# A change to a kernel

A Trainium2 kernel in Tile for eight cores. Each change is traced through the code before it is run; then its result is given, and at the end why.

## The inputs

From the reference program:

~~~python
kernel_name = 'mk_seq_preln_d1_jaxref_r4_0d9228'
~~~

The reference program's inputs, by name, type and shape, before any split over the cores:

~~~text
L0_attn_x: bfloat16 [2, 2048, 256]
L0_attn_Wq: bfloat16 [256, 256]
L0_attn_bq: bfloat16 [256]
L0_attn_Wk: bfloat16 [256, 256]
L0_attn_bk: bfloat16 [256]
L0_attn_Wv: bfloat16 [256, 256]
L0_attn_bv: bfloat16 [256]
L0_attn_Wo: bfloat16 [256, 256]
L0_attn_bo: bfloat16 [256]
L0_attn_nrope_freq: bfloat16 [1]
L0_ffn_gate_w: bfloat16 [8, 256]
L0_ffn_w_up: bfloat16 [8, 768, 256]
L0_ffn_w_down: bfloat16 [8, 256, 384]
L0_ffn_sg_gate: bfloat16 [384, 256]
L0_ffn_sg_up: bfloat16 [384, 256]
L0_ffn_sg_down: bfloat16 [256, 384]
~~~

## The kernel

This version passes the check below.

~~~python
import math
import numpy as np
from concourse import mybir
from concourse.libnrt import (
    PhysicalAddress,
    get_dma_mask_from_physical,
    logical_to_physical_core_id,
)
import concourse.bass as bass
BF = mybir.dt.bfloat16
F32 = mybir.dt.float32
U32 = mybir.dt.uint32
AF = mybir.ActivationFunctionType
ALU = mybir.AluOpType
ET = mybir.EngineType
ALL8 = ("core_a", "core_b", "hbm")
GROUPS = [list(range(8))]
EPS = 1e-5
PI_LO = 3.1415925
def input_shard_spec():
    return {
        "L0_attn_x": ("core_a", ("core_b", "hbm"), None),
        "L0_ffn_w_up": (ALL8, None, None),
        "L0_ffn_w_down": (ALL8, None, None),
    }
def rank_address(arm, rank):
    logical = arm.logical - arm.logical % 8 + rank
    phys = logical_to_physical_core_id(logical, arm.node_id_4, trn_type="TRN2")
    return PhysicalAddress.from_phys(phys, node_id=arm.node_id_4)
def send_to(cc, arm, rank, out_ap, in_ap, sem):
    pa = rank_address(arm, rank)
    mask = get_dma_mask_from_physical(arm.pa.phys, pa.phys)
    cc.remote_dma(
        out_ap,
        in_ap,
        remote_sem=sem,
        pid=pa.pnc,
        routing_id=pa.rid,
        dma_engine_mask=mask,
    )
def arrivals_at(arm, rank, senders):
    me = rank_address(arm, rank)
    return sum(bin(get_dma_mask_from_physical(rank_address(arm, r).phys, me.phys)).count("1") for r in senders)
def kernel(tc, ins, outs):
    nc = tc.nc
    x_d = ins["L0_attn_x"]
    out = outs[0]
    part = np.arange(128)
    d = part % 64
    spatial = d >= 32
    j = (d - 32) % 16
    cols = np.zeros((128, 4), np.float32)
    cols[:, 0] = np.where(spatial, -j / 16.0, 0.0)
    cols[:, 1] = np.where(spatial, 2.0 * math.pi / 2047.0 * (1 - 3e-7), 0.0)
    cols[:, 2] = np.where(d < 48, 1.0, -1.0)
    cols[:, 3] = -math.pi / 2
    cols_d = nc.inline_tensor(cols, name="rope_cols")
    off_d = nc.inline_tensor(
        np.repeat(np.arange(4, dtype=np.float32)[:, None] * 512, 128, 1), name="rope_off")
    ident_d = nc.inline_tensor(np.eye(128).astype(mybir.dt.np(BF)), name="ident")
    with (
        tc.sbuf_pool(name="const", bufs=1) as cp,
        tc.sbuf_pool(name="work", bufs=1) as wp,
        tc.psum_pool(name="ps", bufs=1) as pp,
        tc.manual_schedule(engines={ET.PE, ET.Activation, ET.DVE}),
    ):
        def big(name, dt=F32):
            w = 512 if dt == F32 else 1024
            return pp.tile([128, 2, w], dt, name=name, tag="sc", bufs=3)
        def acc_tile(name, dt=F32):
            return pp.tile([128, 512 if dt == F32 else 1024], dt, name=name, tag="acc", bufs=2)
        x_sb = cp.tile([128, 4, 256], BF, name="x_sb")
        xr = x_d[0].rearrange("(a p) e -> p a e", p=128)
        freq = cp.tile([128, 1], BF, name="freq")
        rcol = cp.tile([128, 4], F32, name="rcol")
        ident = cp.tile([128, 128], BF, name="ident_b")
        wqk = cp.tile([128, 2, 2, 256], BF, name="wqk")
        wv = cp.tile([128, 2, 256], BF, name="wv")
        wo = cp.tile([128, 2, 256], BF, name="wo")
        brow = cp.tile([1, 2, 256], BF, name="brow")
        bvc = cp.tile([128, 2], BF, name="bvc")
        bob = cp.tile([128, 256], BF, name="bob")
        gate = cp.tile([8, 256], BF, name="gate")
        raw_up = cp.tile([128, 2, 6, 256], BF, name="raw_up")
        raw_dn = cp.tile([128, 2, 2, 384], BF, name="raw_dn")
        offc = cp.tile([128, 1], F32, name="offc")
        nc.sync.dma_start(out=x_sb[:, 0:2], in_=xr[:, 0:2])
        nc.scalar.dma_start(out=freq[:], in_=ins["L0_attn_nrope_freq"][None, :].to_broadcast([128, 1]))
        nc.sync.dma_start(out=x_sb[:, 2:4], in_=xr[:, 2:4])
        nc.scalar.dma_start(out=rcol[:], in_=cols_d[:, :])
        nc.scalar.dma_start(out=ident[:], in_=ident_d[:, :])
        def load_row(i, n):
            nc.sync.dma_start(out=brow[:, i], in_=ins[n][None, :])
        def load_kp(t, n):
            nc.sync.dma_start(out=t, in_=ins[n][:, :].rearrange("(k p) e -> p k e", p=128))
        load_kp(wqk[:, 0], "L0_attn_Wk")
        load_kp(wqk[:, 1], "L0_attn_Wq")
        load_row(0, "L0_attn_bk")
        load_row(1, "L0_attn_bq")
        load_kp(wv[:], "L0_attn_Wv")
        nc.sync.dma_start(out=raw_up[:, 0], in_=ins["L0_ffn_w_up"][0].rearrange("(f p) e -> p f e", p=128))
        nc.sync.dma_start(out=raw_dn[:, 0], in_=ins["L0_ffn_w_down"][0].rearrange("(k p) f -> p k f", p=128))
        nc.sync.dma_start(out=bvc[:], in_=ins["L0_attn_bv"][:].rearrange("(k p) -> p k", p=128))
        nc.sync.dma_start(out=raw_up[:, 1, 0:3], in_=ins["L0_ffn_sg_gate"][:, :].rearrange("(f p) e -> p f e", p=128))
        nc.sync.dma_start(out=raw_up[:, 1, 3:6], in_=ins["L0_ffn_sg_up"][:, :].rearrange("(f p) e -> p f e", p=128))
        nc.sync.dma_start(out=raw_dn[:, 1], in_=ins["L0_ffn_sg_down"][:, :].rearrange("(k p) f -> p k f", p=128))
        load_kp(wo[:], "L0_attn_Wo")
        nc.sync.dma_start(out=bob[:], in_=ins["L0_attn_bo"][None, :].to_broadcast([128, 256]))
        nc.sync.dma_start(out=gate[:], in_=ins["L0_ffn_gate_w"][:, :])
        ones = cp.tile([128, 512], BF, name="ones")
        nc.vector.memset(ones[:], 1.0)
        def warm(n):
            wt = acc_tile("warm")
            for _ in range(n):
                nc.tensor.matmul(wt[:], ones[:, 0:128], ones[:], start=True, stop=True)
        warm(11)
        nc.scalar.preload_act_table(AF.Silu)
        th = cp.tile([128, 1], F32, name="th")
        nc.scalar.activation(th[:], freq[:], AF.Tanh, scale=0.5)
        mhalf = cp.tile([128, 2], F32, name="mhalf")
        pos = cp.tile([128, 512], F32, name="pos")
        iota8 = cp.tile([128, 8], F32, name="iota8")
        def rstd_of(var_ap, n, name):
            ve = wp.tile([128, n], F32, name=name + "_ve", bufs=2)
            nc.vector.tensor_scalar(ve[:], var_ap, EPS, None, ALU.add)
            r = wp.tile([128, n], F32, name=name + "_r", bufs=2)
            nc.gpsimd.tensor_tensor(r[:], ve[:], mhalf[:, 0:n], ALU.pow)
            return r
        wsw = cp.tile([128, 2, 2, 256], BF, name="wsw")
        def swap_cols(src, dst, eng):
            s = src.rearrange("p (g t c) -> p g t c", t=2, c=16)
            t = dst.rearrange("p (g t c) -> p g t c", t=2, c=16)
            eng(t[:, :, 0], s[:, :, 1])
            eng(t[:, :, 1], s[:, :, 0])
        mv = cp.tile([128, 4, 2], F32, name="mv")
        xn = cp.tile([128, 4, 256], BF, name="xn")
        xnT = cp.tile([128, 2, 512], BF, name="xnT")
        u = cp.tile([128, 512], F32, name="u")
        ua = cp.tile([128, 512], F32, name="ua")
        sin_t = cp.tile([128, 512], BF, name="sin_t")
        cos_t = cp.tile([128, 512], BF, name="cos_t")
        swap_cols(wqk[:, 0].rearrange("p k e -> p (k e)"), wsw[:, 0].rearrange("p k e -> p (k e)"), nc.scalar.copy)
        rs = []
        bsw = cp.tile([1, 2, 256], BF, name="bsw")
        base = cp.tile([128, 1], F32, name="base")
        invf = cp.tile([128, 1], F32, name="invf")
        invs = cp.tile([128, 1], F32, name="invs")
        uoff = cp.tile([128, 1], F32, name="uoff")
        with tc.manual_schedule(engines={ET.Pool}):
            nc.gpsimd.memset(mhalf[:], -0.5)
            pid = nc.gpsimd.partition_id()
            nc.gpsimd.dma_start(out=offc[:], in_=off_d[bass.ds(pid % 4, 1), :].rearrange("a p -> p a"))
            nc.gpsimd.iota(pos[:], pattern=[[1, 512]], base=0, channel_multiplier=0, allow_small_or_imprecise_dtypes=True)
            for hh in range(2):
                sts = []
                for t in (hh * 2, hh * 2 + 1):
                    st = wp.tile([128, 6], F32, name="st", bufs=4)
                    nc.vector.bn_stats(st[:], x_sb[:, t])
                    sts.append(st)
                for t in (hh * 2, hh * 2 + 1):
                    nc.vector.bn_aggr(mv[:, t], sts[t % 2][:])
                rs.append(rstd_of(mv[:, hh * 2:hh * 2 + 2, 1], 2, "ln1"))
                if hh == 0:
                    nc.vector.tensor_scalar(base[:], th[:], 1700.0, 10000.0, ALU.mult, ALU.add)
                    nc.gpsimd.tensor_tensor(invf[:], base[:], rcol[:, 0:1], ALU.pow)
            nc.gpsimd.iota(iota8[:], pattern=[[1, 8]], base=0, channel_multiplier=0, allow_small_or_imprecise_dtypes=True)
            swap_cols(brow[:, 0:2].rearrange("p a e -> p (a e)"), bsw[:].rearrange("p a e -> p (a e)"), nc.gpsimd.tensor_copy)
            swap_cols(wqk[:, 1].rearrange("p k e -> p (k e)"), wsw[:, 1].rearrange("p k e -> p (k e)"), nc.gpsimd.tensor_copy)
        bcol = cp.tile([128, 8], F32, name="bcol")
        def bias_columns():
            bps = bank("bps")
            for i in range(2):
                for m in range(2):
                    c = (i * 2 + m) * 2
                    nc.tensor.matmul(bps[:, c:c + 1], brow[:, i, m * 128:(m + 1) * 128], ones[0:1, 0:1], start=True, stop=True)
                    nc.tensor.matmul(bps[:, c + 1:c + 2], bsw[:, i, m * 128:(m + 1) * 128], ones[0:1, 0:1], start=True, stop=True)
            nc.vector.tensor_copy(bcol[:], bps[:, 0:8])
        def hs(hh):
            return slice(hh * 256, hh * 256 + 256)
        def transpose_half(hh):
            r1 = rs[hh]
            tp = acc_tile("tp", BF)
            for q in range(2):
                t = hh * 2 + q
                nc.vector.tensor_scalar(xn[:, t], x_sb[:, t], mv[:, t, 0:1], r1[:, q:q + 1], ALU.subtract, ALU.mult)
                for k in range(2):
                    nc.tensor.transpose(tp[:, k * 256 + q * 128:k * 256 + (q + 1) * 128], xn[:, t, k * 128:(k + 1) * 128], ident[:])
            return tp
        def evac_half(hh, tp):
            nc.scalar.copy(xnT[:, :, hs(hh)], tp[:, 0:512].rearrange("p (k q) -> p k q", k=2))
        kv0 = [cp.tile([128, 1552], BF, name=f"kv0{s}") for s in range(4)]
        k1 = [cp.tile([128, 512], BF, name=f"k1{s}") for s in range(4)]
        kT = [[t[:, 0:512] for t in kv0], [t[:] for t in k1]]
        vv = [t[:, 512:1552].rearrange("p (c h e) -> p c h e", c=4, h=4) for t in kv0]
        qT = cp.tile([128, 2, 512], BF, name="qT")
        nc.gpsimd.memset(vv[0][:, :, :, 64:65], 1.0)
        def project(i, m, hh, ps):
            for v, w in enumerate((wqk, wsw)):
                for k in range(2):
                    nc.tensor.matmul(ps[v], w[:, i, k, m * 128:(m + 1) * 128], xnT[:, k, hs(hh)], start=(k == 0), stop=(k == 1))
            return ps
        def rope(ps, i, m, cs, dst, add=None, act=False):
            c = (i * 2 + m) * 2
            n = cs.stop - cs.start
            ta = wp.tile([128, 512], BF, name="ta", bufs=4)
            tb = wp.tile([128, 512], BF, name="tb", bufs=4)
            for v, (t, tab) in ((1, (tb, sin_t)), (0, (ta, cos_t))):
                if act:
                    pa = wp.tile([128, 512], BF, name="pa", bufs=4)
                    nc.scalar.activation(pa[:, 0:n], ps[v], AF.Identity, bias=bcol[:, c + v:c + v + 1])
                    nc.vector.tensor_tensor(t[:, 0:n], pa[:, 0:n], tab[:, cs], ALU.mult)
                else:
                    nc.vector.scalar_tensor_tensor(t[:, 0:n], ps[v], bcol[:, c + v:c + v + 1], tab[:, cs], ALU.add, ALU.mult)
            def final():
                (add or nc.vector).tensor_tensor(dst[:, cs], ta[:, 0:n], tb[:, 0:n], ALU.add)
            return final
        def two(ps):
            return ps[:, 0:256], ps[:, 256:512]
        def bank(name):
            return big(name)[:, 0]
        def kT0(m):
            return kT[m][0]
        def own_v(a, eng):
            vps = acc_tile(f"vps{a}")
            for t in (a * 2, a * 2 + 1):
                for k in range(2):
                    nc.tensor.matmul(vps[:, (t % 2) * 256:(t % 2 + 1) * 256], xnT[:, k, t * 128:(t + 1) * 128], wv[:, k], start=(k == 0), stop=(k == 1))
            eng(vv[0][:, a * 2:a * 2 + 2, :, 0:64], vps[:].rearrange("p (b h e) -> p b h e", b=2, h=4))
        tp0 = transpose_half(0)
        nc.vector.tensor_tensor(invs[:], invf[:], rcol[:, 1:2], ALU.mult)
        nc.vector.tensor_scalar(uoff[:], offc[:], invs[:], -PI_LO, ALU.mult, ALU.add)
        nc.vector.tensor_scalar(u[:], pos[:], invs[:], uoff[:], ALU.mult, ALU.add)
        evac_half(0, tp0)
        nc.scalar.activation(sin_t[:], u[:], AF.Sin, scale=rcol[:, 2:3])
        warm(2)
        pk00 = project(0, 0, 0, two(bank("pk00")))
        tp1 = transpose_half(1)
        nc.vector.scalar_tensor_tensor(ua[:], u[:], -1.0, u[:], ALU.mult, ALU.max)
        bias_columns()
        nc.scalar.activation(cos_t[:], ua[:], AF.Sin, bias=rcol[:, 3:4])
        evac_half(1, tp1)
        pq00 = project(1, 0, 0, two(bank("pq00")))
        nc.scalar.preload_act_table(AF.Exp)
        rope(pk00, 0, 0, hs(0), kT0(0))()
        rope(pq00, 1, 0, hs(0), qT[:, 0])()
        own_v(0, nc.scalar.copy)
        own_v(1, nc.scalar.copy)
        pk01 = project(0, 0, 1, two(bank("pk01")))
        rope(pk01, 0, 0, hs(1), kT0(0))()
        pq01 = project(1, 0, 1, two(bank("pq01")))
        rope(pq01, 1, 0, hs(1), qT[:, 0])()
        def own_k1(hh):
            rope(project(0, 1, hh, two(acc_tile(f"pk1{hh}"))), 0, 1, hs(hh), kT0(1))()
        def own_q1(hh):
            rope(project(1, 1, hh, two(acc_tile(f"pq1{hh}"))), 1, 1, hs(hh), qT[:, 1])()
        def exchange(bufs, stream):
            with tc.collective(replica_groups=GROUPS, shared_outs=[bufs[s][:] for s in (1, 2, 3)], sems=3, stream=stream) as cc:
                for arm in tc.SwitchCoreId([ET.Pool], n=256):
                    r = arm.logical % 8
                    for s in (1, 2, 3):
                        send_to(cc, arm, r // 4 * 4 + (r - s) % 4, bufs[s][:], bufs[0][:], cc.sems[s - 1])
                for s in (1, 2, 3):
                    cc.wait_inc(cc.sems[s - 1], 16, acquire=[bufs[s][:]])
        wt_own = cp.tile([128, 2304], BF, name="wt_own")
        wt_sh = cp.tile([128, 2304], BF, name="wt_sh")
        wt_all = cp.tile([128, 8, 2304], BF, name="wt_all")
        def tr_up(which, dst, k):
            tp = acc_tile("tw", BF) if which == 0 else big("tw", BF)[:, 0]
            for f in range(6):
                nc.tensor.transpose(tp[:, f * 128:(f + 1) * 128], raw_up[:, which, f, k * 128:(k + 1) * 128], ident[:])
            nc.vector.tensor_copy(dst[:, k * 768:(k + 1) * 768], tp[:, 0:768])
        def tr_down(which, dst):
            tp = acc_tile("tw2", BF) if which == 0 else big("tw2", BF)[:, 0]
            for f in range(3):
                for k in range(2):
                    c = (f * 2 + k) * 128
                    nc.tensor.transpose(tp[:, c:c + 128], raw_dn[:, which, k, f * 128:(f + 1) * 128], ident[:])
            nc.vector.tensor_copy(dst[:, 1536:2304], tp[:, 0:768])
        def gather_weights():
            with tc.collective(replica_groups=GROUPS, shared_outs=[wt_all[:]], sems=1, stream="w") as cc:
                inc = cc.remote_dma_broadcast_einops(wt_all[:], wt_own[:], remote_sem=cc.sems[0], repeat="R p f -> S p R f")
                cc.wait_inc(cc.sems[0], inc, acquire=[wt_all[:]])
        gateT = cp.tile([128, 2, 8], BF, name="gateT")
        def tr_gate():
            gps = big("gps", BF)[:, 0]
            for k in range(2):
                nc.tensor.transpose(gps[:, k * 8:(k + 1) * 8], gate[:, k * 128:(k + 1) * 128], ident[0:8, 0:8])
            nc.vector.tensor_copy(gateT[:].rearrange("p k e -> p (k e)"), gps[:, 0:16])
        def scores(half, m, s, c2, warmup=0):
            sc = big("sc")
            for _ in range(warmup):
                nc.tensor.matmul(sc[:, 0], ones[:, 0:128], ones[:], start=True, stop=True)
            for kc in range(2):
                for jj in range(2):
                    nc.tensor.matmul(
                        sc[:, jj, kc * 256:(kc + 1) * 256],
                        kT[m][s][jj * 64:(jj + 1) * 64, (c2 * 2 + kc) * 128:(c2 * 2 + kc + 1) * 128],
                        qT[jj * 64:(jj + 1) * 64, m, half * 256:(half + 1) * 256],
                        start=True, stop=True)
            return sc
        def exps(sc, s):
            if s == 0:
                p = wp.tile([128, 2, 512], BF, name="p0", bufs=8)
            else:
                p = wp.tile([128, 2, 512], BF, name="p", bufs=6)
            nc.scalar.activation(p[:], sc[:], AF.Exp, scale=0.125)
            return p
        def attn_av(acc, p, m, s, c2, first, last):
            for kc in range(2):
                for jj in range(2):
                    for qt in range(2):
                        f = first and kc == 0 and jj == 0 and qt == 0
                        nc.tensor.matmul(
                            acc[:, qt, jj],
                            p[:, jj, kc * 256 + qt * 128:kc * 256 + (qt + 1) * 128],
                            vv[s][:, c2 * 2 + kc, m * 2 + jj],
                            start=f, stop=(last and kc == 1), skip_group_check=True)
        ao = [cp.tile([128, 2, 4, 64], BF, name=f"ao{h}") for h in range(2)]
        lsum = [cp.tile([128, 2, 2, 2], F32, name=f"lsum{h}") for h in range(2)]
        xb = cp.tile([128, 4, 256], F32, name="xb")
        def residual():
            bw = big("bw")[:, 0]
            for k in range(2):
                nc.tensor.matmul(bw[:, 0:256], bvc[:, k:k + 1].to_broadcast([128, 128]), wo[:, k], start=(k == 0), stop=(k == 1))
            bsum = cp.tile([128, 256], F32, name="bsum")
            nc.vector.tensor_tensor(bsum[:], bw[:, 0:256], bob[:], ALU.add)
            for t in range(4):
                nc.gpsimd.tensor_tensor(xb[:, t], x_sb[:, t], bsum[:], ALU.add)
        def normalise(half, m, acc):
            nc.vector.tensor_copy(lsum[half][:, :, m], acc[:, :, :, 64])
            rl = wp.tile([128, 2, 2, 1], F32, name="rl", bufs=2)
            nc.vector.reciprocal(rl[:, :, :, 0], lsum[half][:, :, m])
            nc.vector.tensor_tensor(ao[half][:, :, m * 2:m * 2 + 2], acc[:, :, :, 0:64], rl[:].to_broadcast([128, 2, 2, 64]), ALU.mult)
        fins = {key: cp.tile([128, 8, w], BF, name=f"fin{key[0]}{key[1]}") for key, w in (((0, 0), 512), ((1, 0), 256), ((1, 1), 256))}
        class Half:
            pass
        def chain(half):
            h = Half()
            def misc(name, dt=F32):
                if half == 0:
                    return big(name, dt)[:, 0]
                return acc_tile(name, dt)
            def stage_wo_t():
                tp = misc("tp2", BF)
                for k in range(2):
                    for qt in range(2):
                        nc.tensor.transpose(tp[:, k * 256 + qt * 128:k * 256 + (qt + 1) * 128], ao[half][:, qt, k * 2:k * 2 + 2].rearrange("p h e -> p (h e)"), ident[:])
                h.aoT = wp.tile([128, 2, 256], BF, name="aoT", bufs=2)
                nc.vector.tensor_copy(h.aoT[:].rearrange("p k q -> p (k q)"), tp[:, 0:512])
            def stage_wo():
                ps = misc("ops")
                for qt in range(2):
                    o = ps[:, qt * 256:(qt + 1) * 256]
                    for k in range(2):
                        nc.tensor.matmul(o, h.aoT[:, k, qt * 128:(qt + 1) * 128], wo[:, k], start=(k == 0), stop=(k == 1))
                h.x2 = wp.tile([128, 2, 256], F32, name="x2", bufs=2)
                mv2 = wp.tile([128, 2, 2], F32, name="mv2", bufs=2)
                nc.vector.tensor_tensor(h.x2[:].rearrange("p a b -> p (a b)"), ps[:], xb[:, half * 2:half * 2 + 2].rearrange("p a b -> p (a b)"), ALU.add)
                for qt in range(2):
                    st = wp.tile([128, 6], F32, name="st", bufs=4)
                    nc.vector.bn_stats(st[:], h.x2[:, qt])
                    nc.vector.bn_aggr(mv2[:, qt], st[:])
                h.mv2, h.r2 = mv2, rstd_of(mv2[:, :, 1], 2, "ln2")
            def stage_xn():
                mv2, r2 = h.mv2, h.r2
                h.xn2 = wp.tile([128, 2, 256], BF, name="xn2", bufs=2)
                for qt in range(2):
                    nc.vector.tensor_scalar(h.xn2[:, qt], h.x2[:, qt], mv2[:, qt, 0:1], r2[:, qt:qt + 1], ALU.subtract, ALU.mult)
            def stage_xt():
                h.xT = wp.tile([128, 2, 256], BF, name="xT", bufs=2)
                tp = misc("tp3", BF)
                for k in range(2):
                    for qt in range(2):
                        nc.tensor.transpose(tp[:, k * 256 + qt * 128:k * 256 + (qt + 1) * 128], h.xn2[:, qt, k * 128:(k + 1) * 128], ident[:])
                nc.vector.tensor_copy(h.xT[:].rearrange("p k q -> p (k q)"), tp[:, 0:512])
            def stage_gate():
                lg = misc("lg")
                for qt in range(2):
                    for k in range(2):
                        nc.tensor.matmul(lg[:, qt * 8:(qt + 1) * 8], h.xT[:, k, qt * 128:(qt + 1) * 128], gateT[:, k], start=(k == 0), stop=(k == 1))
                lgs = wp.tile([128, 2, 8], F32, name="lgs", bufs=2)
                nc.vector.tensor_copy(lgs[:].rearrange("p a b -> p (a b)"), lg[:, 0:16])
                mx = wp.tile([128, 2, 8], F32, name="mx", bufs=2)
                mi = wp.tile([128, 2, 8], U32, name="mi", bufs=2)
                for qt in range(2):
                    nc.vector.max(mx[:, qt], lgs[:, qt])
                dl = wp.tile([128, 2], F32, name="dl", bufs=2)
                nc.vector.tensor_tensor(dl[:], mx[:, :, 0], mx[:, :, 1], ALU.subtract)
                h.tw = wp.tile([128, 2], F32, name="tw", bufs=2)
                h.dl = dl
                for qt in range(2):
                    nc.vector.max_index(mi[:, qt], mx[:, qt], lgs[:, qt])
                mf = wp.tile([128, 2, 2, 1], F32, name="mf", bufs=2)
                nc.vector.tensor_copy(mf[:, :, :, 0], mi[:, :, 0:2])
                oh = wp.tile([128, 2, 2, 8], F32, name="oh", bufs=2)
                nc.vector.tensor_tensor(oh[:], iota8[:, None, None, :].to_broadcast([128, 2, 2, 8]), mf[:].to_broadcast([128, 2, 2, 8]), ALU.is_equal)
                h.oh = oh
            def stage_comb():
                oh = h.oh
                nc.scalar.activation(h.tw[:], h.dl[:], AF.Tanh, scale=0.5)
                w12 = wp.tile([128, 2, 2, 1], F32, name="w12", bufs=2)
                nc.vector.tensor_scalar(w12[:, :, 0, 0], h.tw[:], 0.5, 0.5, ALU.mult, ALU.add)
                nc.vector.tensor_scalar(w12[:, :, 1, 0], h.tw[:], -0.5, 0.5, ALU.mult, ALU.add)
                nc.vector.tensor_tensor(oh[:], oh[:], w12[:].to_broadcast([128, 2, 2, 8]), ALU.mult)
                h.comb = wp.tile([128, 2, 8], BF, name="comb", bufs=2)
                nc.vector.tensor_tensor(h.comb[:], oh[:, :, 0], oh[:, :, 1], ALU.add)
                h.cbs = wp.tile([128, 8, 256], BF, name="cbs", bufs=2)
                h.xs = wp.tile([128, 8, 2, 256], BF, name="xs", bufs=2)
            def stage_cb(g):
                cb = misc("cb")
                for e in range(2):
                    for qt in range(2):
                        c = e * 256 + qt * 128
                        nc.tensor.matmul(cb[:, c:c + 128], h.comb[:, qt, g * 2 + e:g * 2 + e + 1].to_broadcast([128, 128]), ident[:], start=True, stop=True)
                nc.scalar.copy(h.cbs[:, g * 2:g * 2 + 2].rearrange("p e q -> p (e q)"), cb[:])
            def stage_xs(e):
                nc.vector.tensor_tensor(h.xs[:, e], h.xT[:], h.cbs[:, None, e].to_broadcast([128, 2, 256]), ALU.mult)
            h.wo_t, h.wo, h.xn, h.xt, h.gate, h.comb_, h.cb, h.xs_ = stage_wo_t, stage_wo, stage_xn, stage_xt, stage_gate, stage_comb, stage_cb, stage_xs
            return h
        halves = [chain(h) for h in range(2)]
        order = [(h, m, 0, c) for m in range(2) for h in range(2) for c in range(2)]
        order += [(h, m, s, c) for h in range(2) for s in (1, 2, 3) for m in range(2) for c in range(2)]
        fillers = {
            0: [lambda: exchange(kv0, "kv")],
            1: [lambda: exchange(k1, "k1")],
            4: [lambda: tr_up(0, wt_own, 0)],
            5: [lambda: tr_up(0, wt_own, 1)],
            6: [lambda: tr_down(0, wt_own), gather_weights],
            11: [lambda: tr_up(1, wt_sh, 0)],
            13: [lambda: tr_up(1, wt_sh, 1)],
            15: [lambda: tr_down(1, wt_sh)],
            16: [tr_gate],
            17: [residual],
        }
        def clear_fin(key):
            nc.vector.memset(fins[key][:, 1:8], 0.0)
        for k, key in ((7, (0, 0)), (9, (1, 0)), (10, (1, 1))):
            fillers.setdefault(k, []).append(lambda key=key: clear_fin(key))
        hA, hB = halves
        for k, st in ((21, hA.wo_t), (22, hA.wo), (24, hA.xn), (26, hA.xt), (27, hA.gate), (29, hA.comb_)):
            fillers.setdefault(k, []).append(st)
        LOOK = 2
        n = len(order)
        sc_q, p_q, accs = {}, {}, {}
        def emit_scores(i):
            sc_q[i] = scores(*order[i], warmup={2: 1, 4: 1, 5: 1}.get(i, 0))
        own_at = {8: (0, 0, 0), 9: (0, 0, 1), 10: (0, 1, 0), 11: (0, 1, 1), 22: (1, 0, 0), 24: (1, 0, 1), 26: (1, 1, 0), 28: (1, 1, 1)}
        def emit_av(i):
            h, m, s, c = order[i]
            first = (h, m) not in accs
            if first:
                accs[(h, m)] = acc_tile("acc")[:, 0:260].rearrange("p (a b e) -> p a b e", a=2, b=2)
            last = s == 3 and c == 1
            attn_av(accs[(h, m)], p_q[i], m, s, c, first, last)
            if last:
                normalise(h, m, accs[(h, m)])
        for i in range(LOOK):
            emit_scores(i)
        own_k1(0)
        own_q1(0)
        early = {0: lambda: own_k1(1), 1: lambda: own_q1(1)}
        for i in range(n):
            p_q[i] = exps(sc_q[i], order[i][2])
            if i + LOOK < n:
                emit_scores(i + LOOK)
            if i in early:
                early[i]()
            if i >= 1 and order[i - 1][2]:
                emit_av(i - 1)
            if i in own_at:
                h_, m_, c_ = own_at[i]
                emit_av(order.index((h_, m_, 0, c_)))
            for f in fillers.get(i, []):
                f()
        nc.scalar.preload_act_table(AF.Silu)
        dst_all = out[:, :, :].flatten_outer_dims().rearrange("(r h t p) e -> h p r t e", r=8, h=2, t=2, p=128)
        def finish(half, qts, yp):
            c0, c1 = qts[0] * 256, (qts[-1] + 1) * 256
            fin = fins[(half, qts[0])]
            nc.vector.tensor_tensor(fin[:, 0], yp[:, c0:c1], halves[half].x2[:].rearrange("p a b -> p (a b)")[:, c0:c1], ALU.add)
            with tc.collective(replica_groups=GROUPS, shared_outs=[fin[:, 1:8]], sems=1, stream=f"fin{half}{qts[0]}") as cc:
                for arm in tc.SwitchCoreId([ET.Pool], n=256):
                    r = arm.logical % 8
                    if r == 0:
                        cc.wait_entry_barrier(synchronizes=[])
                        cc.wait_inc(cc.sems[0], arrivals_at(arm, 0, range(1, 8)), acquire=[fin[:, 1:8]])
                    else:
                        send_to(cc, arm, 0, fin[:, r], fin[:, 0], cc.sems[0])
            for i, t in enumerate(qts):
                nc.sync.dma_start(out=dst_all[half][:, :, t], in_=fin[:, :, i * 256:(i + 1) * 256])
        def weights(e):
            return wt_sh[:] if e == 0 else wt_all[:, e - 1]
        def plain(h, es):
            us = [(h, e, f, 0, 256) for e in es for f in range(3)]
            return [us[i:i + 2] for i in range(0, len(us), 2)]
        groups = plain(0, [0]) + plain(0, range(1, 9)) + plain(1, range(5))
        for q in range(2):
            for e in range(5, 9):
                groups.append([(1, e, f, q * 128, 128) for f in range(3)])
        yps = {}
        def up(group):
            gu = big("gu")
            guf = gu[:].rearrange("p a b -> p (a b)")
            wd = group[0][4]
            ng = len(group)
            for b, (h, e, f, q0, _) in enumerate(group):
                w = weights(e)
                hf = halves[h]
                for part_ in range(2):
                    for k in range(2):
                        c0 = k * 768 + part_ * 384 + f * 128
                        o0 = b * 2 * wd + part_ * wd
                        xin = hf.xT[:, k, q0:q0 + wd] if part_ == 0 or e == 0 else hf.xs[:, e - 1, k, q0:q0 + wd]
                        nc.tensor.matmul(guf[:, o0:o0 + wd], w[:, c0:c0 + 128], xin, start=(k == 0), stop=(k == 1))
            v = guf[:, 0:ng * 2 * wd].rearrange("p (b g q) -> p b g q", b=ng, g=2)
            s = wp.tile([128, 512], BF, name="s", bufs=4)
            hh = wp.tile([128, 512], BF, name="h", bufs=4)
            sv = s[:, 0:ng * wd].rearrange("p (b q) -> p b q", b=ng)
            hv = hh[:, 0:ng * wd].rearrange("p (b q) -> p b q", b=ng)
            nc.scalar.activation(sv, v[:, :, 0], AF.Silu)
            nc.vector.tensor_tensor(hv, sv, v[:, :, 1], ALU.mult)
            return hv
        def down(group, hv):
            for b, (h, e, f, q0, wd) in enumerate(group):
                if h not in yps:
                    yps[h] = acc_tile("yp")
                w = weights(e)
                for qt in range(q0 // 128, (q0 + wd) // 128):
                    c0 = qt * 128 - q0
                    nc.tensor.matmul(yps[h][:, qt * 256:(qt + 1) * 256], hv[:, b, c0:c0 + 128], w[:, 1536 + f * 256:1536 + (f + 1) * 256],
                                     start=(e == 0 and f == 0 and qt == 0), stop=(e == 8 and f == 2), skip_group_check=True)
            h, e, f, q0, wd = group[-1]
            if (e, f) == (8, 2):
                finish(h, list(range(q0 // 128, (q0 + wd) // 128)), yps[h])
        steps = {
            0: [lambda: hA.xs_(1)],
            1: [lambda: hA.xs_(2), lambda: hA.cb(2), hB.wo_t],
            2: [lambda: hA.xs_(3), hB.wo],
            3: [lambda: hA.xs_(4), lambda: hA.cb(3)],
            4: [lambda: hA.xs_(5), hB.xn],
            5: [lambda: hA.xs_(6), hB.xt],
            6: [lambda: hA.xs_(7), hB.gate],
            7: [hB.comb_],
            8: [lambda: hB.cb(0)],
            9: [lambda: hB.cb(1), lambda: hB.xs_(0), lambda: hB.xs_(1)],
            10: [lambda: hB.cb(2), lambda: hB.xs_(2), lambda: hB.xs_(3)],
            11: [lambda: hB.cb(3), lambda: hB.xs_(4), lambda: hB.xs_(5)],
            12: [lambda: hB.xs_(6), lambda: hB.xs_(7)],
        }
        hv = {}
        hv[0] = up(groups[0])
        emit_av(n - 1)
        hA.cb(0)
        hv[1] = up(groups[1])
        hA.xs_(0)
        hA.cb(1)
        for i, g in enumerate(groups):
            if i + 2 < len(groups):
                hv[i + 2] = up(groups[i + 2])
            for st in steps.get(i, []):
                st()
            down(g, hv[i])
~~~

## The check

Each version is built for the chip and then run in the instruction-level simulator with its race detector on. The run must end, and the outputs must be finite and agree with the reference within bounds. A version can fail by a data race, a semaphore race, a deadlock, NaN or inf, wrong values, a read of memory that it has not written, or a refusal by the build. The simulator fills memory that was never written with NaN and refuses most reads of bytes that still belong to an earlier tile. Tile gives a tile its slot at its first write; tiles of one tag take their slots in the order in which the code first writes them, while other ready work may be reordered; a deadlock over slots is found when the kernel is built.

## Change 1, to the kernel above

~~~diff
--- before.py
+++ after.py
@@ -13,6 +13,11 @@
 AF = mybir.ActivationFunctionType
 ALU = mybir.AluOpType
 ET = mybir.EngineType
+AX = mybir.AxisListType
+I32 = mybir.dt.int32
+L_MIN = 1e-20
+L_MAX = 1e30
+GUARD = (ET.PE, ET.Activation, ET.DVE, ET.Pool)
 ALL8 = ("core_a", "core_b", "hbm")
 GROUPS = [list(range(8))]
 EPS = 1e-5
@@ -216,6 +221,8 @@
             return final
         def two(ps):
             return ps[:, 0:256], ps[:, 256:512]
+        def big_bank(name):
+            return big(name)[:, 0]
         def bank(name):
             return big(name)[:, 0]
         def kT0(m):
@@ -336,6 +343,11 @@
             pass
         def chain(half):
             h = Half()
+            h.x2 = cp.tile([128, 2, 256], F32, name=f"x2_{half}")
+            h.xT = cp.tile([128, 2, 256], BF, name=f"xT_{half}")
+            h.comb = cp.tile([128, 2, 8], BF, name=f"comb_{half}")
+            h.cbs = cp.tile([128, 8, 256], BF, name=f"cbs_{half}")
+            h.xs = cp.tile([128, 8, 2, 256], BF, name=f"xs_{half}")
             def misc(name, dt=F32):
                 if half == 0:
                     return big(name, dt)[:, 0]
@@ -353,7 +365,6 @@
                     o = ps[:, qt * 256:(qt + 1) * 256]
                     for k in range(2):
                         nc.tensor.matmul(o, h.aoT[:, k, qt * 128:(qt + 1) * 128], wo[:, k], start=(k == 0), stop=(k == 1))
-                h.x2 = wp.tile([128, 2, 256], F32, name="x2", bufs=2)
                 mv2 = wp.tile([128, 2, 2], F32, name="mv2", bufs=2)
                 nc.vector.tensor_tensor(h.x2[:].rearrange("p a b -> p (a b)"), ps[:], xb[:, half * 2:half * 2 + 2].rearrange("p a b -> p (a b)"), ALU.add)
                 for qt in range(2):
@@ -367,7 +378,6 @@
                 for qt in range(2):
                     nc.vector.tensor_scalar(h.xn2[:, qt], h.x2[:, qt], mv2[:, qt, 0:1], r2[:, qt:qt + 1], ALU.subtract, ALU.mult)
             def stage_xt():
-                h.xT = wp.tile([128, 2, 256], BF, name="xT", bufs=2)
                 tp = misc("tp3", BF)
                 for k in range(2):
                     for qt in range(2):
@@ -402,10 +412,7 @@
                 nc.vector.tensor_scalar(w12[:, :, 0, 0], h.tw[:], 0.5, 0.5, ALU.mult, ALU.add)
                 nc.vector.tensor_scalar(w12[:, :, 1, 0], h.tw[:], -0.5, 0.5, ALU.mult, ALU.add)
                 nc.vector.tensor_tensor(oh[:], oh[:], w12[:].to_broadcast([128, 2, 2, 8]), ALU.mult)
-                h.comb = wp.tile([128, 2, 8], BF, name="comb", bufs=2)
                 nc.vector.tensor_tensor(h.comb[:], oh[:, :, 0], oh[:, :, 1], ALU.add)
-                h.cbs = wp.tile([128, 8, 256], BF, name="cbs", bufs=2)
-                h.xs = wp.tile([128, 8, 2, 256], BF, name="xs", bufs=2)
             def stage_cb(g):
                 cb = misc("cb")
                 for e in range(2):
@@ -418,6 +425,51 @@
             h.wo_t, h.wo, h.xn, h.xt, h.gate, h.comb_, h.cb, h.xs_ = stage_wo_t, stage_wo, stage_xn, stage_xt, stage_gate, stage_comb, stage_cb, stage_xs
             return h
         halves = [chain(h) for h in range(2)]
+        flags = [cp.tile([1, 1], I32, name=f"flag{h}") for h in range(2)]
+        def check_sums(half, tile):
+            l = lsum[half][:].rearrange("p a b c -> p (a b c)")
+            lo = wp.tile([128, 8], F32, name="lo", bufs=2)
+            good = wp.tile([128, 8], BF, name="good", bufs=2)
+            nc.vector.tensor_scalar(lo[:], l, L_MIN, None, ALU.is_ge)
+            nc.vector.scalar_tensor_tensor(good[:], l, L_MAX, lo[:], ALU.is_le, ALU.mult)
+            ps = tile("chk")
+            nc.tensor.matmul(ps[0:1, 0:8], ones[:, 0:1], good[:], start=True, stop=True)
+            cnt = wp.tile([1, 1], F32, name="cnt", bufs=2)
+            nc.vector.reduce_sum(cnt[:], ps[0:1, 0:8], AX.X)
+            nc.vector.tensor_copy(flags[half][:], cnt[:])
+        def exact_attention(half):
+            for qt in range(2):
+                q0 = half * 256 + qt * 128
+                for m in range(2):
+                    for jj in range(2):
+                        rows = slice(jj * 64, (jj + 1) * 64)
+                        sc = [big("xsc") for _ in range(2)]
+                        for s in range(4):
+                            nc.tensor.matmul(sc[s // 2][:, s % 2], qT[rows, m, q0:q0 + 128], kT[m][s][rows], start=True, stop=True)
+                        mx = wp.tile([128, 3], F32, name="xmx", bufs=2)
+                        for b in range(2):
+                            nc.vector.reduce_max(mx[:, b:b + 1], sc[b][:].rearrange("p a b -> p (a b)"), AX.X)
+                        nc.vector.tensor_tensor(mx[:, 2:3], mx[:, 0:1], mx[:, 1:2], ALU.max)
+                        nm = wp.tile([128, 1], F32, name="xnm", bufs=2)
+                        nc.vector.tensor_scalar(nm[:], mx[:, 2:3], -0.125, None, ALU.mult)
+                        pr = [wp.tile([128, 2, 512], BF, name="p0", bufs=8)[:].rearrange("p a b -> p (a b)") for _ in range(2)]
+                        for b in range(2):
+                            nc.scalar.activation(pr[b], sc[b][:].rearrange("p a b -> p (a b)"), AF.Exp, bias=nm[:], scale=0.125)
+                        pt = big("xpt", BF)
+                        for c in range(16):
+                            nc.tensor.transpose(pt[:, c // 8, c % 8 * 128:(c % 8 + 1) * 128], pr[c // 8][:, c % 8 * 128:(c % 8 + 1) * 128], ident[:])
+                        ptb = [wp.tile([128, 2, 512], BF, name="p0", bufs=8)[:].rearrange("p a b -> p (a b)") for _ in range(2)]
+                        for b in range(2):
+                            nc.vector.tensor_copy(ptb[b], pt[:, b])
+                        av = acc_tile("xav")
+                        for c in range(16):
+                            nc.tensor.matmul(av[:, 0:65], ptb[c // 8][:, c % 8 * 128:(c % 8 + 1) * 128], vv[c // 4][:, c % 4, m * 2 + jj], start=(c == 0), stop=(c == 15))
+                        rl = wp.tile([128, 1], F32, name="xrl", bufs=2)
+                        nc.vector.reciprocal(rl[:], av[:, 64:65])
+                        nc.vector.tensor_scalar(ao[half][:, qt, m * 2 + jj], av[:, 0:64], rl[:], None, ALU.mult)
+        def load_flag(half):
+            return nc.values_load(flags[half][0:1, 0:1], engines=GUARD, min_val=0, max_val=1024,
+                                  skip_runtime_bounds_check_because="the flag is a count of 1024 comparisons")
         order = [(h, m, 0, c) for m in range(2) for h in range(2) for c in range(2)]
         order += [(h, m, s, c) for h in range(2) for s in (1, 2, 3) for m in range(2) for c in range(2)]
         fillers = {
@@ -437,6 +489,7 @@
         for k, key in ((7, (0, 0)), (9, (1, 0)), (10, (1, 1))):
             fillers.setdefault(k, []).append(lambda key=key: clear_fin(key))
         hA, hB = halves
+        fillers[23] = [lambda: check_sums(0, big_bank)]
         for k, st in ((21, hA.wo_t), (22, hA.wo), (24, hA.xn), (26, hA.xt), (27, hA.gate), (29, hA.comb_)):
             fillers.setdefault(k, []).append(st)
         LOOK = 2
@@ -472,7 +525,6 @@
                 emit_av(order.index((h_, m_, 0, c_)))
             for f in fillers.get(i, []):
                 f()
-        nc.scalar.preload_act_table(AF.Silu)
         dst_all = out[:, :, :].flatten_outer_dims().rearrange("(r h t p) e -> h p r t e", r=8, h=2, t=2, p=128)
         def finish(half, qts, yp):
             c0, c1 = qts[0] * 256, (qts[-1] + 1) * 256
@@ -548,6 +600,11 @@
             12: [lambda: hB.xs_(6), lambda: hB.xs_(7)],
         }
         hv = {}
+        with tc.If(load_flag(0) < 1024):
+            exact_attention(0)
+            for st in (hA.wo_t, hA.wo, hA.xn, hA.xt, hA.gate, hA.comb_):
+                st()
+        nc.scalar.preload_act_table(AF.Silu)
         hv[0] = up(groups[0])
         emit_av(n - 1)
         hA.cb(0)
~~~

### Trace

1. Hunks in order.
 - Header: names `AX`, `I32`, `L_MIN`, `L_MAX`, `GUARD`.
 - `big_bank`: bank 0 of a "sc" tile (3 slots of two banks).
 - `chain`: `x2`, `xT`, `comb`, `cbs`, `xs` become one `cp` tile per half; five `wp` tiles with bufs=2 go.
 - `flags`, `check_sums`, `exact_attention`, `load_flag`: tags lo, good, cnt, xmx, xnm, xrl; shared p0, sc, acc.
 - `fillers[23]`: `check_sums(0, big_bank)`.
 - `preload_act_table(AF.Silu)` moves behind a new `tc.If(load_flag(0) < 1024)`, which encloses `exact_attention(0)` and six hA stages.

2. Why the tiles moved to `cp`. A stage called again inside the If would otherwise bind `h.x2`, `h.xT`, `h.comb`, `h.cbs`, `h.xs` to fresh tiles, unwritten when the branch is skipped. Now `hA.wo` at i=22, `hA.xt` at 26 and `hA.comb_` at 29 write the same bytes that the branch may overwrite. `cbs` and `xs` are written after the If by `hA.cb` and `hA.xs_`. Do any names rebound in the branch leak past it? `h.aoT`, `h.xn2`, `h.mv2`, `h.r2`, `h.dl`, `h.tw`, `h.oh` are rebound, but later hA code uses only `h.comb`, `h.cbs`, `h.xT`, `h.xs` and `halves[0].x2`, all `cp` tiles. No unwritten tile is read on the skipped path.

3. Is `lsum[0]` complete at i=23? Positions 8..19 of `order` are half 0. Position 17 is (0,0,3,1), emitted by `emit_av(i - 1)` at i=18; position 19 is (0,1,3,1), emitted at i=20. Each calls `normalise`, writing `lsum[0][:, :, m]`. Both columns of m exist, so all 8 values per partition are written before the filler runs.

4. The count. `lo` is 0/1 fp32; `good` is `(l <= L_MAX) * lo`, 0/1 in bf16, exact. The matmul takes `ones[:, 0:1]` and `good` (128 x 8), output `ps[0:1, 0:8]`, each entry at most 128. `reduce_sum` into fp32 `cnt` gives at most 1024 = 128*8, exact, then is copied to int32. VectorE reads PSUM as its only tensor input there, and GpSimd is not involved. Softmax sums of 2048 exponentials with moderate scores lie between 1e-20 and 1e30, so the flag is 1024 and the branch is skipped on ordinary inputs.

5. Slots for "chk". At i=23, `exps(sc_q[23])` has consumed tile 23, while 24 and 25 are out. That is two of three "sc" slots, so "chk" takes the third. It is released by `reduce_sum`; scores 26 at i=24 comes after `exps` of 24. `fillers[23] =` overwrites nothing, since 21, 22, 24, 26, 27, 29 are the later keys.

6. Slots for "acc" across the If. `emit_av(n - 1)` stays behind it, so `accs[(1, 1)]` is still open. `accs[(1, 0)]` ended with position 29, emitted at i=30 and read by `normalise`. One of two slots is free. The branch first-writes "xav" eight times. Would the second need the slot held by (1,1), whose release lies after the If? Slots come from a free pool, and the unchanged tail shows it: `yps[0]` keeps one slot while hB's "tp2", "ops", "tp3", "lg" and four "cb" tiles pass through the other. Each "xav" is freed by its final `tensor_scalar`. No cycle.

7. Slots for "sc" in the branch: two "xsc" and one "xpt" make three, and no scores tile is pending because `exps` of 31 is done. "xsc" are freed by the two activations before the next trip. The six stages use one "sc" tile each. "p0": four per trip, 8 slots; the eight earlier p0 tiles are consumed by own_at 28 at the latest.

8. PSUM state. "acc" is two banks and "sc" six, eight in all. Any `start=True` in the branch clears bits only in its own bank, per the Trainium skill's PSUM page. The open (1,1) accumulation has its own bank, so its bits survive.

9. Shapes in the branch. Scores: `qT[rows, m, q0:q0+128]` is 64 x 128 and `kT[m][s][rows]` is 64 x 512, one bank each. Row tiles at 0 and 64 use different trips, separated by tile waits. Chunk c of 16 maps to source s=c//4 both in `pr[c // 8]` and `vv[c // 4]`. Transposes write bf16 with unit step, 8 x 128 = 1024 elements = 2048 bytes, one bank. `av[:, 0:65]` matches the 65 columns of `vv`. The operands are legal.

10. Engines in the branch. PE, ACT and DVE work directly; `rstd_of` in `hA.wo` uses Pool. `GUARD` lists all four; no DMA is issued inside, so SP is not needed. Does any engine reach the If waiting on something after it? The flag depends on i=23 work; exchanges and `gather_weights` come from fillers 0, 1, 6; the fin collectives are traced later. Nothing before the If waits on work behind it. Tile generates the semaphores, including for skipped bodies.

11. Space. Big tiles in bytes per partition: wt_all 36864, wt_own+wt_sh 9216, raw 9216, kv0 12416, k1 4096, xs 16384, cbs 8192, fins 16384, weights, rows, gate and ident 9472, x_sb through qT with ones 17408, ao 2048, xb 4096, bsum 1024, wqk family included; sum 146816. p0 and p 28672, ta/tb 8192, s and h 8192, aoT, x2, xn2, xT 10240: 202112. Small tags add about 2400 bytes, giving about 204500 against about 212800. The moved tiles cost the same bytes (two `wp` slots against two `cp` tiles); new small tiles add about 500 bytes at 32 each. It fits.

12. Activation tables. `Exp` and `Tanh` occur in the branch, and the Silu preload now follows it. The ScalarE page says the back end puts a load before any activation needing one, so order affects time, not values.

13. `flags[1]` is never written nor read, so it holds no live data. Half 1 is unguarded, which alters nothing on ordinary inputs.

14. Weighing. No fault was found on the taken or the skipped path. The riskiest access is the branch's use of "acc" while `accs[(1, 1)]` is open, closed by the free slot left after `normalise` of (1,0) in `emit_av(i - 1)` at i=30. What remains open is how the builder accepts `values_load` and an If under manual scheduling; no printed line decides against it. The forecast is a pass.

Verdict before the run: it passes the check (chance of passing: 69 in 100).

### Result

The version deadlocked.

~~~text
concourse.bass_interp.DeadlockException: Deadlock detected!
Tile xav_2593 (needed by I-2555, BassTileConditionalBlock from kernel.py::603) is waiting for a slot of tag 'acc' of pool 'ps' (bufs=2); only 1 of that tag's slots is held (by acc_2358), but this control-flow block can't start until as many are free as its body uses.
If the tiles on a line above must be live at the same time, raise bufs= for their tag or give some of them another tag.
Core 0, ins I-3071, InstLoadActFuncSet from kernel.py::607 deadlocked waiting for instruction I-2555, BassTileConditionalBlock from kernel.py::603 to start in instruction I-3071
Core 0, ins I-3073, InstMatmult from kernel.py::566 deadlocked waiting for instruction I-3044, InstTensorCopy from kernel.py::385 to complete in instruction I-3073
Core 0, ins I-3073, InstMatmult from kernel.py::566 deadlocked waiting for instruction I-3046, InstMatmult from kernel.py::390 to start in instruction I-3073
Core 0, ins I-3073, InstMatmult from kernel.py::566 deadlocked waiting for instruction I-2555, BassTileConditionalBlock from kernel.py::603 to start in instruction I-3073
Core 0, ins I-3074, InstMatmult from kernel.py::566 deadlocked waiting for instruction I-3044, InstTensorCopy from kernel.py::385 to complete in instruction I-3074
Core 0, ins I-3074, InstMatmult from kernel.py::566 deadlocked waiting for instruction I-3046, InstMatmult from kernel.py::390 to start in instruction I-3074
Core 0, ins I-3074, InstMatmult from kernel.py::566 deadlocked waiting for instruction I-3073, InstMatmult from kernel.py::566 to start in instruction I-3074
Core 0, ins I-3075, InstMatmult from kernel.py::566 deadlocked waiting for in
~~~

## Trying a fix

The message says that the block from line 603 needs a slot of tag 'acc' for xav_2593, that acc_2358 holds one of the two, and that the block cannot start until as many are free as its body uses. In `exact_attention`, `acc_tile("xav")` runs eight times, so the body rotates through both. The held tile is likely `accs[(1, 1)]`: only its last product, `emit_av(n - 1)`, and its `normalise` are still open, and they stand behind the new `tc.If`. The If waits for a release that comes after it. Step 6 counted one free slot as enough. One repair is to close that accumulation before the If. Moving `emit_av(n - 1)` keeps the branch as written. At that point tags "sc" and "p0" have no tile with a later reader, so all 3 and 8 slots can be free.

~~~diff
--- before.py
+++ after.py
@@ -601,4 +601,5 @@
         }
         hv = {}
+        emit_av(n - 1)
         with tc.If(load_flag(0) < 1024):
             exact_attention(0)
@@ -607,5 +608,4 @@
         nc.scalar.preload_act_table(AF.Silu)
         hv[0] = up(groups[0])
-        emit_av(n - 1)
         hA.cb(0)
         hv[1] = up(groups[1])
~~~

`emit_av(n - 1)` needs only `p_q[31]` and the open accumulator, both ready before the If, and `normalise` then frees the slot. Both "acc" slots are free when the block starts, and no tile of "sc" or "p0" crosses it. The move adds no tile and no bytes. What remains is a fault that the deadlock hid: the flag load on four engines, or a race around the skipped body. None shows in the printed lines, so a pass is likelier. Chance of passing: 80 in 100.

The patched version passed the check.

The run confirms that closing `accs[(1, 1)]` before the If ends the deadlock; the patched version was not run on a chip. The patch cures the fault for the check and keeps the guard. By step 4 the branch is skipped on ordinary inputs, so the pass does not show that the values it would compute are right. It gives up issuing `up(groups[0])` ahead of the last product. One `xav` tile shared by all trips is another possible mend, not run. "needs only `p_q[31]` and the open accumulator" is false: `emit_av(n - 1)` also reads `vv[3]`.

## Why change 1 failed

The deciding rule comes from the message: a control-flow block starts only when as many slots of a tag are free as its body uses for the tiles that it first-writes. Tile schedules an If as one unit, so no instruction from outside can free a slot between two trips of the body. Before the change no conditional block first-wrote an `acc` tile. Each `acc` tile waited for its own slot alone, and one free slot could serve such tiles in turn while another tile stayed open.

On a chip. The build stops while the instructions are being ordered, so no program exists and nothing reaches a chip.

The trace in hindsight. Step 6 went wrong. It counted correctly, "One of two slots is free", then closed with "Each "xav" is freed by its final `tensor_scalar`. No cycle." It assumed that one free slot lets the block start, as in straight-line code. Its comparison, `yps[0]` holding a slot while the hB tiles pass, stands outside any control-flow block, so it says nothing of an If, which is scheduled as one unit.

The printed order showed the danger: `acc_tile("xav")` is called repeatedly under `tc.If`, while `emit_av(n - 1)`, which leads to the release of (1,1), comes after it. Step 10's "Nothing before the If waits on work behind it" left out the If itself. Step 14 repeated the error by naming this access the riskiest and closing it with the free slot.

Step 7's "The six stages use one "sc" tile each" is also false: `hA.wo_t`, `hA.wo`, `hA.xt` and `hA.gate` take one each, while `hA.xn` and `hA.comb_` take none. The deadlock does not turn on it. The counts in steps 3 and 5 hold on recount. The patched version passed, so the deadlock hid no second fault that this check finds.

To carry over. When a `tc.If` body first-writes tiles of a tag, compare the slots that the body counts as using with those free before the block starts. A tile whose last reader stands after the If, in an order that `tc.manual_schedule` keeps, leaves its slot unavailable, and rotation inside the body cannot be relied on to make do with the rest.
